# A change to a kernel

A Trainium2 kernel in raw Bass. Each change is traced through the code before it is run; then its result is given, and at the end why.

## The inputs

From the reference program:

~~~python
kernel_name = 'mk_hybrid_d1_jaxref_r8_9e6b59'
~~~

The reference program's inputs, by name, type and shape:

~~~text
L0_attn_a_x: float32 [8, 256, 256]
L0_attn_a_w_qkv: float32 [256, 768]
L0_attn_a_w_out: float32 [256, 256]
L0_attn_a_q_gain: float32 [16]
L0_attn_b_key: float32 [2, 256, 256]
L0_attn_b_value: float32 [2, 256, 256]
L0_attn_b_Wqkv: float32 [768, 256]
L0_attn_b_Wproj: float32 [256, 256]
L0_attn_b_bproj: float32 [256]
L0_ffn_router_w: float32 [256, 64]
L0_ffn_router_bias: float32 [64]
L0_ffn_wg: float32 [64, 256, 64]
L0_ffn_wu: float32 [64, 256, 64]
L0_ffn_wd: float32 [64, 64, 256]
L0_ffn_swg: float32 [2, 256, 256]
L0_ffn_swu: float32 [2, 256, 256]
L0_ffn_swd: float32 [2, 256, 256]
~~~

## The kernel

This version passes the check below. Parts that the changes do not touch are left out, as marked.

~~~python
from contextlib import ExitStack
import numpy as np
import concourse.bass as bass
from concourse import mybir
F32 = mybir.dt.float32
BF16 = mybir.dt.bfloat16
I32 = mybir.dt.int32
U32 = mybir.dt.uint32
ALU = mybir.AluOpType
ACT = mybir.ActivationFunctionType
AX = mybir.AxisListType
P = 128
B, S, D = 8, 256, 256
NT = B * S // P
TB = S // P
GT = 4
GROUPS = NT // GT
KC = D // P
H, HD = 16, 16
VW = 32
E, FF, K = 64, 64, 4
SH = 512
SC = SH // P
# ... lines 24 to 35 left out
EARLY = 6
class Signal:
    def __init__(self, sem, per_run):
        self.sem, self.per_run = sem, per_run
# ... lines 40 to 53 left out
def build(nc, t):
    with ExitStack() as ctx:
        def sb(name, shape, dt=F32):
            return ctx.enter_context(nc.sbuf_tensor(name, shape, dt))
        def signal(name, per_run=0):
            return Signal(ctx.enter_context(nc.semaphore(name)), per_run)
        X = sb("X", [P, NT, D])
# ... lines 61 to 73 left out
        ident = sb("ident", [P, P])
# ... lines 75 to 102 left out
        big = sb("big", [P, 2 * NT * D])
        v_all = big[:, 0:NT * D].rearrange("p (i h d) -> p i h d", i=NT, h=H)
        xn_all = big[:, 0:NT * D].rearrange("p (i d) -> p i d", i=NT)
        xnt_all = big[:, NT * D:].rearrange("p (c n) -> p c n", c=KC)
        y_all = big[:, NT * D:].rearrange("p (i d) -> p i d", i=NT)
# ... lines 108 to 119 left out
        gring = [spill[:, D * i:D * (i + 1)] for i in range(12)] + [tables[:, D * i:D * (i + 1)] for i in range(GRING - 12)]
        tmp = sb("tmp", [P, 8800])
        qr = [tmp[:, 0:1024], tmp[:, 1024:2048]]
        sq = tmp[:, 2048:3072]
        nrm = tmp[:, 3072:3328]
        rinv = tmp[:, 3328:3584]
        qf = [tmp[:, 3584:4608], tmp[:, 4608:5632]]
        res = tmp[:, 5632:6656]
        rt = tmp[:, 6656:7168]
        pt = [at.bitcast(BF16).rearrange("p (s n) -> p s n", s=3) for at in (arena[:, 8192:9728], tmp[:, 7168:8704])]
        prob = [tmp[:, 512 * i:512 * i + 512] for i in range(8)]
        vb = [tmp[:, 4096 + 1024 * i:5120 + 1024 * i].rearrange("p (t h w) -> p t h w", t=TB, h=H) for i in range(3)]
        ot = [tmp[:, 7168 + 256 * i:7424 + 256 * i] for i in range(2)]
        yrow = tmp[:, 7680:8192]
        yt = tmp[:, 8192:8704]
        ytb = [arena[:, 1024 + 512 * i:1536 + 512 * i] for i in range(2)]
        mx = tmp[:, 8704:8736].rearrange("p (t h) -> p t h", h=H)
        hide = sb("hide", [P, 2 * P], BF16)
        masked = sb("masked", [P, 2, 3 * P], BF16)
        rs = tmp[:, 8752:8760]
        rem = tmp[:, 8760:8776]
        nmx = [sb(f"nmx{i}", [P, GT])[:, :] for i in range(2)]
        place_prod = spill[:, 0:1024]
        lb = spill[:, 0:256]
        pairk = spill[:, 256:512].bitcast(BF16).rearrange("p (a n) -> p a n", a=GT)
        slotmap = spill[:, 1024:1280].rearrange("p (i e) -> p i e", i=GT)
        far = spill[:, 1280:1536].rearrange("p (i e) -> p i e", i=GT)
# ... lines 147 to 156 left out
        idxb = spill[:, 2656:2664].bitcast(BF16)
        slotf = spill[:, 2664:2680]
        owner = spill[:, 2680:2684]
        tef = spill[:, 2684:2685]
        cnt_i = spill[:, 2688:2752].bitcast(I32)
# ... lines 162 to 174 stand in the diff
        xdt = [tmp[:, 5120 + 512 * i:5632 + 512 * i].rearrange("p (c n) -> p c n", c=KC) for i in range(4)]
        eh = [tmp[:, 2048 + 128 * i:2176 + 128 * i] for i in range(4)]
        eth = [tmp[:, 3456 + 128 * i:3584 + 128 * i] for i in range(2)]
        eg = [tmp[:, 3712 + 128 * i:3840 + 128 * i] for i in range(2)]
        zero = sb("zero", [P, D])
        ps = [ctx.enter_context(nc.psum_tensor(f"ps{i}", [P, 512], F32)) for i in range(8)]
# ... lines 181 to 205 left out
        lg_read = signal("lg_read", GROUPS)
        xnt_ready, gate = signal("xnt_ready", 8), signal("gate", 4 * B)
        lg_done, nmx_ready, ex_ready = signal("lg_done", GROUPS), signal("nmx_ready", GROUPS), signal("ex_ready", GROUPS)
        topk = signal("topk")
        msk_ready, rank_done, rank_out = signal("msk_ready", GROUPS), signal("rank_done", GROUPS), signal("rank_out", GROUPS)
        cum_ready, rp_ready = signal("cum_ready", GROUPS), signal("rp_ready", NT)
        slot_ready, tef_ready, teT_done, te_ready = signal("slot_ready", 4), signal("tef_ready", 1), signal("teT_done", 1), signal("te_ready", 1)
        zeroed, scattered = signal("zeroed"), signal("scattered", 16 * NT * K)
        gu_done, sth_ready, sga_ready, sg_ready = signal("gu_done", 16), signal("sth_ready", 16), signal("sga_ready", 16), signal("sg_ready", 16)
        sd_done, sx_added = signal("sd_done", 8), signal("sx_added", 8)
# ... lines 216 to 222 left out
        g_in = [signal(f"g_in{i}", 16 * NT * K // GRING) for i in range(GRING)]
        g_used = signal("g_used", NT * K)
        bstat_done, baggr_done = signal("bstat_done"), signal("baggr_done")
        bve_ready, bsd_ready, brstd_ready, stored = signal("bve_ready"), signal("bsd_ready"), signal("brstd_ready"), signal("stored")
        FIRST = ("ident", "wqk0", "wv0")
        SECOND = ("gain", "headsum", "headsel", "rotm", "cs")
        CONSTS = [(cload, "cload"), (ident[:, :], "ident"), (rotm[:, :], "rotm"), (headsum[:, :], "headsum"), (headsel, "headsel"),
# ... lines 230 to 243 left out
        pairk_ready, msum_ready = signal("pairk_ready", GROUPS), signal("msum_ready", GROUPS)
        cum0, cum_half, disp = signal("cum0"), signal("cum_half", GROUPS), signal("disp")
# ... lines 246 to 248 left out
        def barrier(e, name):
            barriers[name] = barriers.get(name, 0) + 1
            e.drain().then_inc(phase_end.sem, 1)
            e.wait_ge(phase_end.sem, 3 * barriers[name])
# ... lines 253 to 266 left out
                for a in range(2):
                    e.dma_start(dn[FF * half:FF * half + FF, :, a, :], down[half, a]).then_inc(fixed_in[i].sem, 16)
        def score_bank(n):
            return ps[(0, 1, 5)[n % 3]]
        def causal(r):
            return r == 0
        def turn_bank(r, b):
            return ps[7] if b >= TB else ps[b if r == 0 else 2 + b]
        def rank_bank(r, g):
            return ps[6] if g else ps[1 if r == 0 else 4]
        @block.sync
        def _(sp):
            source = {name: dst for dst, name in CONSTS}
            def load_x(q):
                sp.dma_start(X[:, q * NT // 4:(q + 1) * NT // 4, :], x_tiles[:, q * NT // 4:(q + 1) * NT // 4, :]).then_inc(x_in[q].sem, 16)
            load_x(0)
# ... lines 283 to 293 left out
            def clear_tiles(b):
                n = NTILE // B
                sp.dma_start(xd.rearrange("(p a) d -> p a d", a=NTILE)[:, bass.ds(b * n, n), :],
                             zero[:, :].rearrange("p (a d) -> p a d", a=1).broadcast_to([P, n, D])).then_inc(zeroed.sem, 16)
            sp.wait_ge(setup_done.sem, 2)
            for r in range(2):
# ... lines 300 to 346 left out
                if r == 0:
                    for b in range(B):
                        n = NTILE // B
                        sp.dma_start(yd.rearrange("(p a) d -> p a d", a=NTILE)[64:, b * n:b * n + n, :],
                                     zero[64:, :].rearrange("p (a d) -> p a d", a=1).broadcast_to([64, n, D])).then_inc(y_zeroed.sem, 16)
                sp.wait_ge(*te_ready(r, 1))
# ... lines 353 to 357 left out
            for i in range(0, NT, TB):
                sp.wait_ge(*g_used(1, (i + TB) * K))
                sp.dma_start(out_tiles[:, i:i + TB, :], X[:, i:i + TB, :]).then_inc(stored.sem, 16)
            sp.wait_ge(stored.sem, 16 * NT // TB)
        @block.gpsimd
        def _(pool):
            pool.memset(mhalf[:, :], -0.5).then_inc(vpad.sem, 1)
            pool.wait_ge(vpad.sem, 1)
            for r in range(2):
# ... lines 367 to 455 left out
                pool.wait_ge(*te_ready(r, 1))
                pool.wait_ge(*scattered(r, 16 * NT * K))
# ... lines 458 to 479 left out
        def _(pe):
            pe.wait_ge(consts_in.sem, 16 * len(FIRST))
            def late_in(run, b, half):
                pe.wait_ge(*sg_ready(run, 2 * b + half))
                for w, bank in ((swg, ps[4]), (swu, ps[5])):
                    for j in range(2):
                        ch = half * 2 + j
# ... lines 487 to 490 left out
            def late_out(run, b):
                pe.wait_ge(*sg_ready(run, 2 * b + 2))
                pe.wait_ge(*sx_added(run, b))
# ... lines 494 to 498 left out
            for r in range(2):
                if r == 1:
                    barrier(pe, "pe")
                def scores(b, h):
# ... lines 503 to 507 left out
                    for tt in range(TB):
                        keys = (tt + 1) * P if causal(r) else S
                        at = tt * P if causal(r) else tt * S
# ... lines 511 to 614 left out
                def turn_group(b, g):
# ... lines 616 to 619 left out
                    for tt in range(TB):
                        mm = pe.transpose(ps[6][:, tt * P:(tt + 1) * P], ot[g % 2][:, tt * P:(tt + 1) * P], ident[:, :])
                    mm.then_inc(oT_done.sem, 1)
                def turn_output(b):
                    pe.wait_ge(*y_ready(r, b * 4 + 4))
                    for tt in range(TB):
                        for c in range(KC):
                            mm = pe.transpose(ps[6][:, c * S + tt * P:c * S + tt * P + P],
                                              yrow[:, tt * D + c * P:tt * D + (c + 1) * P], ident[:, :])
                    mm.then_inc(yT_done.sem, 1)
                def output(b):
                    pe.wait_ge(yt_ready.sem, b + 1)
                    pe.wait_ge(*neg_out(r, min(2 * b + 4, 2 * B)))
                    for tt in range(TB):
                        for c in range(KC):
                            mm = pe.matmul(ps[7][:, tt * D:(tt + 1) * D], yt[:, c * S + tt * P:c * S + tt * P + P],
# ... lines 636 to 645 left out
                def turn_normal(b):
                    pe.wait_ge(*rp_ready(r, b * TB + TB))
                    if b == TB:
                        pe.wait_ge((x_added if r == 0 else x1_added).sem, B)
                    if b > TB:
                        pe.wait_ge(*xnt_ready(r, b))
                    for tt in range(TB):
                        for c in range(KC):
                            mm = pe.transpose(turn_bank(r, b)[:, c * S + tt * P:c * S + tt * P + P],
                                              xn_all[:, b * TB + tt, c * P:(c + 1) * P], ident[:, :])
                    mm.then_inc(rT_done.sem, 1)
                def logits(g):
                    pe.wait_ge(*xnt_ready(r, 2 * g + 2))
                    pe.wait_ge(*lg_read(r, g))
                    pe.wait_ge(*nmx_ready(r, g))
                    pe.wait_ge(*ex_ready(r, g))
                    for a in range(GT):
                        at = a * E
                        for c in range(KC):
                            mm = pe.matmul(ps[5][:, at:at + E], xnt_all[:, c, (g * GT + a) * P:(g * GT + a + 1) * P],
                                           rw[:, c, :], start=(c == 0), stop=(c == KC - 1))
                    mm.then_inc(lg_done.sem, 1)
                def ranks(g):
                    pe.wait_ge(*msk_ready(r, g + 1))
                    pe.wait_ge(*cum_ready(r, g + 1))
                    pe.wait_ge(*rank_out(r, g))
                    for a in range(GT):
                        at = rank_bank(r, g)[:, a * E:(a + 1) * E]
                        pe.matmul(at, ltri, msk[g % 2][:, a * E:(a + 1) * E], start=True, stop=False)
                        for earlier in range(a):
                            pe.matmul(at, onesb, msk[g % 2][:, earlier * E:(earlier + 1) * E], start=False, stop=False)
                        pe.matmul(at, onesb, cum[g % 2], start=False, stop=True)
                    pe.matmul(rank_bank(r, g)[:, GT * E:GT * E + E], onesb, cum[(g + 1) % 2], start=True, stop=True).then_inc(rank_done.sem, 1)
                for s in range(B + 2):
                    first, second, third = s < B, 1 <= s <= B, s >= 2
                    for h in range(H + 1):
# ... lines 682 to 701 left out
                        if s == B and h == 0 and r == 0:
                            pe.wait_ge(*mx_ready(r, B * H))
                            turn_normal(0)
                            turn_normal(1)
                        if s == B and h == 3 and r == 0:
                            logits(0)
                        if s == B + 1 and h == 3 and r == 0:
                            ranks(0)
                if r == 1:
                    def turn_tile(b):
                        pe.wait_ge(yt1_ready.sem, max(b - 1, 0))
                        for tt in range(TB):
                            for c in range(KC):
                                mm = pe.transpose(ps[b % 2][:, c * S + tt * P:c * S + tt * P + P],
                                                  y_all[:, b * TB + tt, c * P:(c + 1) * P], ident[:, :])
                        mm.then_inc(yT1_done.sem, 1)
                    def project_tile(b):
                        pe.wait_ge(yt1_ready.sem, b + 1)
                        pe.wait_ge(x1_added.sem, max(b - 1, 0))
                        for tt in range(TB):
                            for c in range(KC):
                                mm = pe.matmul(ps[6 + b % 2][:, tt * D:(tt + 1) * D], ytb[b % 2][:, c * S + tt * P:c * S + tt * P + P],
# ... lines 724 to 727 left out
                    for b in range(B):
# ... lines 729 to 731 left out
                        if b in (4, 5):
                            turn_normal(b - 4)
                    logits(0)
                def shared_in(s, half):
                    pe.wait_ge(*sg_ready(r, max(2 * s - 1 + half, 0)))
                    pe.wait_ge(*xnt_ready(r, s + 1))
                    if s == 0 and half == 1:
                        pe.wait_ge(*rank_out(r, 1))
                    for w, bank in ((swg, ps[half]), (swu, ps[2 + half])):
                        for j in range(2):
                            ch = half * 2 + j
                            for c in range(KC):
                                mm = pe.matmul(bank[:, j * S:(j + 1) * S], w[:, c, ch * P:(ch + 1) * P],
                                               xnt_all[:, c, s * S:s * S + S], start=(c == 0), stop=(c == KC - 1))
                    mm.then_inc(gu_done.sem, 1)
                def shared_out(s):
                    pe.wait_ge(*sg_ready(r, s * 2 + 2))
# ... lines 749 to 776 stand in the diff
                    for tt in range(2):
                        for c in range(KC):
                            mm = pe.transpose(ps[s % 2][:, c * 2 * P + tt * P:c * 2 * P + tt * P + P],
                                              xpair[s % XRING][:, tt, c * P:(c + 1) * P], ident[:, :])
                    mm.then_inc(eT_done.sem, 1)
# ... lines 782 to 798 left out
                def down(j):
                    m = j // 2
                    w = fixed_d[m % FRING] if j % 2 == 0 else over_d[m % RING]
                    pe.wait_ge(*eh_ready(r, j + 1))
                    pe.wait_ge(*ya_ready(r, j - 1))
                    pe.wait_ge(*yv_ready(r, j - 1))
                    for tt in range(2):
# ... lines 806 to 815 stand in the diff
                    if 2 <= s <= PAIRS:
                        gate_up(s - 2)
                        gate_up(s - 1)
                if r == 1:
                    barrier(pe, "pe")
                    for b in range(EARLY, B):
# ... lines 822 to 825 left out
        def _(act):
            def copy(dst, src):
                return act.activation(dst, src, ACT.Copy)
            for part in range(3):
                for half in range(2):
                    act.dma_start(hot[KR + 8 * part:KR + 8 * part + 8, 8 * half:8 * half + 8], t["ident"][0:8, 0:8]).then_inc(cload_in.sem, 16)
            act.wait_ge(setup_done.sem, 3)
            act.activation(bsd[:, 0:1], epsu, ACT.Sqrt)
            def late_tanh(run, b, half):
                act.wait_ge(*gu_done(run, 2 * b + half + 1))
                act.wait_ge(*sg_ready(run, 2 * b + half - 1))
                act.activation(late_th[half], ps[4][:, :], ACT.Tanh, scale=0.5).then_inc(sth_ready.sem, 1)
            for r in range(2):
                if r == 1:
                    barrier(act, "act")
                def project_step(s, i, has):
# ... lines 842 to 845 left out
                    if has[1]:
                        act.wait_ge(rinv_ready.sem, s - 1)
                        act.wait_ge(ss_done.sem, s)
                        act.activation(nrm, ps[4][:, 0:S], ACT.Sqrt, bias=epsu).then_inc(nrm_ready.sem, 1)
# ... lines 850 to 875 left out
                def normal_rows(b):
# ... lines 877 to 880 left out
                    for tt in range(TB):
                        act.activation(xn[:, tt, :], X[:, b * TB + tt, :], ACT.Identity, bias=bshift[:, tt:tt + 1],
                                       scale=brstd[:, tt:tt + 1]).then_inc(xn_ready.sem, 1)
# ... lines 884 to 887 left out
                def keep_qk(b):
                    act.wait_ge(*res_ready(r, max(b - 1, 0)))
                    for side in range(2):
                        act.wait_ge(*qk_done(r, b * 2 + side + 1))
                        act.activation(qr[b % 2][:, side * 512:(side + 1) * 512], ps[1 + side][:, :], ACT.Copy,
                                       scale=HD ** -0.5 if side == 0 else 1.0).then_inc(qk_raw.sem, 1)
# ... lines 894 to 900 left out
                else:
# ... lines 902 to 906 left out
                    for b in range(B):
# ... lines 908 to 914 left out
                        if b in (1, 2):
                            late_tanh(0, EARLY + 1, b - 1)
# ... lines 917 to 931 left out
                def exponent(b, h):
# ... lines 933 to 936 left out
                    act.activation(prob[h % 8][:, 0:n], ps[2 + h % 2][:, 0:n], ACT.Exp).then_inc(exp_ready.sem, 1)
                def keep_turned(b):
                    act.wait_ge(*rT_done(r, b + 1))
                    copy(xnt_all[:, :, b * S:b * S + S], turn_bank(r, b)[:, :].rearrange("p (c n) -> p c n", c=KC)).then_inc(xnt_ready.sem, 1)
                for s in range(B + 2):
                    first, second, third = s < B, 1 <= s <= B, s >= 2
                    for h in range(H):
# ... lines 944 to 955 left out
                        if s == B and h in (0, 1) and r == 0:
                            keep_turned(h)
                if r == 1:
                    for b in range(B):
                        act.wait_ge(yT1_done.sem, b + 1)
                        act.wait_ge(op1_done.sem, max(b - 1, 0))
                        copy(ytb[b % 2], ps[b % 2][:, :]).then_inc(yt1_ready.sem, 1)
                        if b in (5, 6):
                            keep_turned(b - 5)
                def exponents(g):
                    act.wait_ge(*nmx_ready(r, g + 1))
                    for a in range(GT):
                        at = a * E
                        ins = act.activation(ex[:, g * GT + a, :], ps[5][:, at:at + E], ACT.Exp, bias=nmx[g % 2][:, a:a + 1])
                    ins.then_inc(ex_ready.sem, 1)
# ... lines 971 to 987 stand in the diff
                    copy(xdt[j % 4].rearrange("p c n -> p (c n)"), ps[j % 2][:, :]).then_inc(ext_ready.sem, 1)
                def first_results(j):
                    act.wait_ge(*ed_done(r, j + 1))
                    act.wait_ge(*y_out[j % YRING](r, 16 * (j // YRING)))
                    copy(ypair[j % YRING][:, 0, :], down_bank(j, 0)[:, 0:D]).then_inc(ya_ready.sem, 1)
                def tanh_gate(j):
                    act.wait_ge(*egu_done(r, j + 1))
                    act.wait_ge(*eg_ready(r, j - 1))
                    act.activation(eth[j % 2], ps[2 + j % 2][:, 0:P], ACT.Tanh, scale=0.5).then_inc(eth_ready.sem, 1)
# ... lines 997 to 1015 left out
                if r == 1:
                    barrier(act, "act")
                    for b in range(EARLY, B):
# ... lines 1019 to 1021 left out
        def _(dve):
# ... lines 1023 to 1038 left out
            def variance(run, b):
# ... lines 1040 to 1042 left out
                dve.wait_ge(stat_done.sem, NT + run * NT + b * TB + TB)
                dve.tensor_scalar(ve[:, b * TB:b * TB + TB], mv[:, b * TB:b * TB + TB, 1], EPS_LN, None, ALU.add).then_inc(ve_ready.sem, 1)
            def normalise(b, done):
                for tt in range(TB):
                    at = bass.ds(b * TB + tt, 1)
# ... lines 1048 to 1050 left out
            def combine(run, b, i, terms=range(TB * K)):
                for m in terms:
                    k, tt = m // TB, m % TB
                    dve.wait_ge(*g_in[i * TB * K + m](run, 16 * (b // 2 + 1) if isinstance(b, int) else (b - i + 2) * 8))
                    if k:
                        dve.wait_ge(*g_used(run, b * TB * K + (m - 1)))
                        settle()
                    at = bass.ds(b * TB + tt, 1)
# ... lines 1059 to 1061 left out
            def batch_norm(b):
                dve.wait_ge(*g_used(0, (b + 1) * TB * K))
# ... lines 1064 to 1090 left out
            def late_gate(run, b, half):
                dve.wait_ge(*sth_ready(run, 2 * b + half + 1))
# ... lines 1093 to 1096 left out
                dve.scalar_tensor_tensor(out=late_g[(b - EARLY) % 2][:, 2 * half:2 * half + 2, :].rearrange("p c n -> p (c n)"),
                                         in0=late_th[half], scalar=0.5, in1=ps[5][:, :],
                                         op0=ALU.mult, op1=ALU.mult).then_inc(sg_ready.sem, 1)
            def late_add(run, b):
                dve.wait_ge(*sd_done(run, b + 1))
                xb = X[:, b * TB:b * TB + TB, :]
                dve.tensor_tensor(xb, xb, ps[6][:, :].rearrange("p (t d) -> p t d", t=TB), ALU.add).then_inc(sx_added.sem, 1)
                dve.wait_ge(*sx_added(run, b + 1))
            for r in range(2):
                if r == 1:
                    barrier(dve, "dve")
                def maximum(b, h):
                    bank = score_bank(b * H + h)
                    dve.wait_ge(*s1_done(r, b * H + h + 1))
                    if causal(r):
                        dve.wait_ge(*mx_ready(r, b * H + h - 1))
                        for tt in range(TB):
                            ins = dve.tensor_tensor_reduce(masked[:, h % 2, tt * P:tt * P + tt * P + P], bank[:, tt * P:tt * P + tt * P + P],
                                                           hide[:, P - tt * P:2 * P], -1.0, 3.0e38, ALU.add, ALU.min, mx[:, tt, h:h + 1])
                    else:
                        ins = dve.tensor_reduce(mx[:, 0:TB, h], bank[:, :].rearrange("p (t n) -> p t n", t=TB), AX.X, ALU.max, negate=True)
                    ins.then_inc(mx_ready.sem, 1)
# ... lines 1119 to 1177 left out
                else:
                    late_gate(0, EARLY, 0)
                    for b in range(B):
# ... lines 1181 to 1191 left out
                        combine(0, b, b % 2, range(6, TB * K))
# ... lines 1193 to 1219 left out
                def split_maxima(b, q):
# ... lines 1221 to 1223 left out
                    hi, mid, lo = (mparts[:, q, :, 8 * k:8 * k + 8] for k in range(3))
                    dve.wait_ge(*mx_ready(r, b * H + 8 * q + 8))
                    dve.wait_ge(*mT_done(r, n - 1))
                    dve.tensor_copy(hi, m).then_inc(hi_ready.sem, 1)
                    dve.wait_ge(*hi_ready(r, n + 1))
                    dve.tensor_tensor(left, m, hi, ALU.subtract).then_inc(rem_ready.sem, 1)
# ... lines 1230 to 1232 left out
                    dve.tensor_tensor(lo, left, mid, ALU.subtract).then_inc(lo_ready.sem, 1)
# ... lines 1234 to 1243 left out
                def clear_ranks():
                    dve.memset(cum[0], 0.0).then_inc(cum0.sem, 1)
                    dve.memset(one64, 1.0).then_inc(cum0.sem, 1)
                    dve.memset(limit, float(P)).then_inc(cum0.sem, 1)
                    dve.memset(tiles[1], 0.0).then_inc(cum0.sem, 1)
                    dve.tensor_scalar(old_at, iot[:, :], float(P), None, ALU.mult).then_inc(cum0.sem, 1)
                    dve.wait_ge(cum0.sem, 5 * r + 5)
                    if r == 0:
                        dve.tensor_copy(iotb[:, :], iot[:, :]).then_inc(topk.sem, 1)
                def pick(g):
                    c0 = 1 + 11 * (g + r * GROUPS)
                    lg = ps[5][:, 0:GT * E].rearrange("p (t e) -> p t e", t=GT)
                    ohg = oh[:, g * GT:g * GT + GT, :, :]
                    m = msk[g % 2].rearrange("p (t e) -> p t e", t=GT)
                    dve.wait_ge(*lg_done(r, g + 1))
                    dve.tensor_tensor(lb.rearrange("p (t e) -> p t e", t=GT), lg,
                                      rb[:, :].rearrange("p (a e) -> p a e", a=1).broadcast_to([P, GT, E]), ALU.add).then_inc(topk.sem, 1)
                    dve.wait_ge(*ex_ready(r, g - 1))
                    dve.tensor_reduce(nmx[g % 2], lg, AX.X, ALU.max, negate=True).then_inc(nmx_ready.sem, 1)
                    dve.wait_ge(topk.sem, c0 + 1)
                    for a in range(GT):
                        dve.max(m8[:, 8 * a:8 * a + 8], lb[:, a * E:(a + 1) * E]).then_inc(topk.sem, 1)
                    dve.wait_ge(topk.sem, c0 + 1 + GT)
                    for a in range(GT):
                        dve.max_index(i8[:, 8 * a:8 * a + 8], m8[:, 8 * a:8 * a + 8], lb[:, a * E:(a + 1) * E]).then_inc(topk.sem, 1)
                    dve.wait_ge(topk.sem, c0 + 1 + 2 * GT)
                    picked = i8.rearrange("p (t k) -> p t k", t=GT)[:, :, 0:K]
                    dve.tensor_copy(idxb.rearrange("p (t k) -> p t k", t=GT), picked).then_inc(topk.sem, 1)
                    dve.wait_ge(topk.sem, c0 + 10)
                    dve.tensor_tensor(ohg.rearrange("p t k e -> p (t k) e"),
                                      iotb[:, :].rearrange("p (a e) -> p a e", a=1).broadcast_to([P, GT * K, E]),
                                      idxb.rearrange("p (a o) -> p a o", o=1).broadcast_to([P, GT * K, E]),
                                      ALU.is_equal).then_inc(topk.sem, 1)
                    dve.wait_ge(topk.sem, c0 + 11)
                    oh2 = ohg.rearrange("p t k e -> p t (k e)")
                    dve.tensor_tensor(pairk, oh2[:, :, 0:2 * E], oh2[:, :, 2 * E:4 * E], ALU.add).then_inc(pairk_ready.sem, 1)
                    dve.wait_ge(*pairk_ready(r, g + 1))
                    dve.wait_ge(*rank_done(r, g - 1))
                    dve.tensor_tensor(m, pairk[:, :, 0:E], pairk[:, :, E:2 * E], ALU.add).then_inc(msk_ready.sem, 1)
                    dve.wait_ge(*msk_ready(r, g + 1))
                    dve.sem_inc(lg_read.sem, 1)
                    dve.tensor_tensor(msum, msk[g % 2][:, 0:2 * E], msk[g % 2][:, 2 * E:4 * E], ALU.add).then_inc(msum_ready.sem, 1)
                    dve.wait_ge(*msum_ready(r, g + 1))
                    dve.tensor_tensor(cumh, cum[g % 2], msum[:, 0:E], ALU.add).then_inc(cum_half.sem, 1)
                    dve.wait_ge(*cum_half(r, g + 1))
                    dve.wait_ge(*rank_done(r, g))
                    dve.tensor_tensor(cum[(g + 1) % 2], cumh, msum[:, E:2 * E], ALU.add).then_inc(cum_ready.sem, 1)
                d = [0]
                def link(ins):
                    d[0] += 1
                    ins.then_inc(disp.sem, 1)
                    dve.wait_ge(disp.sem, disp_base[0] + d[0])
                def place(g):
                    now, was = tiles[g % 2], tiles[(g + 1) % 2]
                    end = ends[g % 2]
                    over = lambda table: table.rearrange("p (a e) -> p a e", a=1).broadcast_to([P, GT, E])
                    rank = rank_bank(r, g)[:, 0:GT * E].rearrange("p (i e) -> p i e", i=GT)
                    dve.wait_ge(*rank_done(r, g + 1))
                    link(dve.tensor_scalar(cnt_i, rank_bank(r, g)[:, GT * E:GT * E + E], float(P - 1), None, ALU.add))
                    dve.tensor_tensor(far, rank, over(limit), ALU.is_ge)
                    link(dve.tensor_single_scalar(cnt_i, cnt_i, 7, ALU.arith_shift_right))
                    dve.tensor_tensor(slotmap, rank, over(old_at), ALU.add).then_inc(rank_out.sem, 1)
                    link(dve.tensor_copy(ntf, cnt_i))
                    link(dve.tensor_scalar(now, ntf, -1.0, 0.0, ALU.add, ALU.max))
                    link(dve.tensor_tensor(grown, now, was, ALU.subtract))
                    link(dve.tensor_tensor_scan(end, one64, grown, 0.0 if g == 0 else ends[(g + 1) % 2][:, E - 1:E], ALU.mult, ALU.add))
                    link(dve.tensor_tensor(new_at, end, now, ALU.subtract))
                    link(dve.tensor_scalar(new_at, new_at, float(P), float((E - 1) * P), ALU.mult, ALU.add))
                    link(dve.tensor_tensor(moved, new_at, old_at, ALU.subtract))
                    link(dve.tensor_tensor(far, far, over(moved), ALU.mult))
                    dve.wait_ge(*rank_out(r, g + 1))
                    link(dve.tensor_tensor(slotmap, slotmap, far, ALU.add))
                    for a in range(GT):
                        ins = dve.tensor_tensor(place_prod[:, a * 256:(a + 1) * 256].rearrange("p (k e) -> p k e", k=K), oh[:, g * GT + a, :, :],
                                                slotmap[:, a:a + 1, :].broadcast_to([P, K, E]), ALU.mult)
                    link(ins)
                    link(dve.tensor_reduce(slotf, place_prod.rearrange("p (a e) -> p a e", e=E), AX.X, ALU.add))
                    dve.tensor_copy(slot[:, 4 * g:4 * g + 4, :].rearrange("p i k -> p (i k)"), slotf).then_inc(slot_ready.sem, 1)
                    link(dve.scalar_tensor_tensor(out=grown, in0=grown, scalar=0.0, in1=moved, op0=ALU.is_gt, op1=ALU.mult))
                    dve.tensor_scalar(limit, now, float(P), float(P), ALU.mult, ALU.add)
                    link(dve.tensor_tensor(old_at, old_at, grown, ALU.add))
                    link(dve.tensor_scalar(cmp, end, jcol[:, 0:1], None, ALU.is_le))
                    link(dve.tensor_reduce(owner[:, g:g + 1], cmp, AX.X, ALU.add))
                    dve.wait_ge(*slot_ready(r, g + 1))
                for s in range(B + 2):
                    first, second, third = s < B, 1 <= s <= B, s >= 2
                    for h in range(H):
# ... lines 1331 to 1339 left out
                        if s == B and h == 4 and r == 0:
                            clear_ranks()
                            pick(0)
                        if s == B + 1 and h == 4 and r == 0:
                            place(0)
# ... lines 1345 to 1361 left out
                def name_tiles():
                    link(dve.scalar_tensor_tensor(out=owner[:, 0:3], in0=owner[:, 0:3], scalar=float(E), in1=owner[:, 0:3],
                                                  op0=ALU.is_lt, op1=ALU.mult))
                    dve.tensor_reduce(tef, owner, AX.X, ALU.add).then_inc(tef_ready.sem, 1)
                def share_tiles():
                    dve.wait_ge(*teT_done(r, 1))
# ... lines 1368 to 1370 left out
                    dve.tensor_copy(te[:, :], two[:, :, 0]).then_inc(te_ready.sem, 1)
                def gates(b):
                    c0 = b * 4 + r * (4 * B)
                    ohb = oh[:, b * TB:b * TB + TB, :, :].rearrange("p t k e -> p (t k) e")
                    pr = prod[:, 0:TB * K * E]
                    for tt in range(TB):
                        ins = dve.tensor_tensor(pr[:, tt * K * E:(tt + 1) * K * E].rearrange("p (k e) -> p k e", k=K), ohb[:, tt * K:(tt + 1) * K, :],
                                                ex[:, b * TB + tt:b * TB + tt + 1, :].broadcast_to([P, K, E]), ALU.mult)
                    ins.then_inc(gate.sem, 1)
                    dve.wait_ge(gate.sem, c0 + 1)
                    dve.tensor_reduce(gk, pr.rearrange("p (a e) -> p a e", e=E), AX.X, ALU.add).then_inc(gate.sem, 1)
                    dve.wait_ge(gate.sem, c0 + 2)
                    dve.tensor_reduce(gs, gk.rearrange("p (t k) -> p t k", t=TB), AX.X, ALU.add).then_inc(gate.sem, 1)
                    dve.wait_ge(gate.sem, c0 + 3)
                    dve.reciprocal(gr, gs).then_inc(gate.sem, 1)
                    dve.wait_ge(gate.sem, c0 + 4)
                    dve.tensor_tensor(comb[:, b * TB:b * TB + TB, :], gk.rearrange("p (t k) -> p t k", t=TB),
# ... lines 1388 to 1402 stand in the diff
                    dve.wait_ge(*rp_ready(r, s * TB + TB))
                    xb = X[:, s * TB:s * TB + TB, :]
                    dve.tensor_tensor(xb, xb, ps[4][:, :].rearrange("p (t d) -> p t d", t=TB), ALU.add).then_inc(sx_added.sem, 1)
                if r == 1:
# ... lines 1407 to 1445 stand in the diff
                    dve.scalar_tensor_tensor(out=eg[j % 2], in0=eth[j % 2], scalar=1.0, in1=bank[:, 0:P],
                                             op0=ALU.add, op1=ALU.mult).then_inc(eg_ready.sem, 1)
                    dve.wait_ge(*eg_ready(r, j + 1))
                    dve.wait_ge(*ed_done(r, j - 3))
                    dve.scalar_tensor_tensor(out=eh[j % 4], in0=eg[j % 2], scalar=0.5, in1=bank[:, P:2 * P],
                                             op0=ALU.mult, op1=ALU.mult).then_inc(eh_ready.sem, 1)
                def second_results(j):
                    dve.wait_ge(*ed_done(r, j + 1))
                    dve.wait_ge(*y_out[j % YRING](r, 16 * (j // YRING)))
                    dve.tensor_copy(ypair[j % YRING][:, 1, :], down_bank(j, 1)[:, 0:D]).then_inc(yv_ready.sem, 1)
                for s in range(2, PAIRS + 4, 2):
                    if 4 <= s:
                        second_results(s - 4)
                        second_results(s - 3)
# ... lines 1460 to 1465 stand in the diff
                    combine(r, 0, 0)
                    late_gate(r, EARLY, 1)
                    combine(r, 1, 1)
                    late_add(r, EARLY)
                    late_gate(r, EARLY + 1, 0)
                    combine(r, 2, 0)
                    late_gate(r, EARLY + 1, 1)
                    combine(r, 3, 1)
                    late_add(r, EARLY + 1)
# ... lines 1475 to 1478 left out
def constants():
# ... lines 1480 to 1488 left out
    half = HD // 2
# ... lines 1490 to 1501 left out
    return dict(cload=cload, ident=eye, rotm=rotm, cs=cs, headsum=headsum, headsel=headsel,
# ... lines 1503 to 1505 left out
def layout(v):
# ... lines 1507 to 1509 left out
    w = g["L0_attn_a_w_qkv"].reshape(D, 3, H, HD)[:, :, EVEN_FIRST, :].reshape(D, 3 * D)
    a["wqk0"], a["wv0"] = chunked(w[:, :2 * D]), chunked(w[:, 2 * D:])
    a["wo0"] = chunked(g["L0_attn_a_w_out"].reshape(H, HD, D)[EVEN_FIRST].reshape(D, D))
    a["gain"] = np.repeat(g["L0_attn_a_q_gain"][EVEN_FIRST], HD).reshape(KC, P).T
    w = g["L0_attn_b_Wqkv"].reshape(H, 3, HD, D).transpose(3, 1, 0, 2).reshape(D, 3 * D)
    a["wqk1"], a["wv1"] = chunked(w[:, :2 * D]), chunked(w[:, 2 * D:])
# ... lines 1516 to 1518 left out
    a["swg"] = chunked(g["L0_ffn_swg"].transpose(1, 0, 2).reshape(D, SH))
    a["swu"] = chunked(g["L0_ffn_swu"].transpose(1, 0, 2).reshape(D, SH))
    a["swd"] = chunked(g["L0_ffn_swd"].reshape(SH, D))
# ... lines 1522 to 1538 left out
~~~

## The check

Each version is built for the chip and then run in the instruction-level simulator with its race detector on. The run must end, and the outputs must be finite and agree with the reference within bounds. A version can fail by a data race, a semaphore race, a deadlock, NaN or inf, wrong values, a read of memory that it has not written, or a refusal by the build. The simulator fills memory that was never written with NaN and refuses most reads of bytes that still belong to an earlier tile.

## Change 1, to the kernel above

~~~diff
--- before.py
+++ after.py
@@ -162,13 +162,12 @@
         ntf = spill[:, 2752:2816]
         one64 = spill[:, 2816:2880]
         duo = sb("duo", [1, P])[:, :]
-        gk = tmp[:, 184:192]
-        gs = tmp[:, 192:194]
-        gr = tmp[:, 194:196]
-        ex = tmp[:, 2304:2304 + NT * E].rearrange("p (i e) -> p i e", i=NT)
-        prod = tmp[:, 512:1536]
-        sth = tmp[:, 5120:6144]
-        sg = [tmp[:, 6144 + 1024 * i:7168 + 1024 * i].rearrange("p (c n) -> p c n", c=SC) for i in range(2)]
+        scored = sb("scored", [P, NT * E + TB * K * E + 16])
+        ex = scored[:, 0:NT * E].rearrange("p (i e) -> p i e", i=NT)
+        prod = scored[:, NT * E:NT * E + TB * K * E]
+        gk, gs, gr = (scored[:, NT * E + TB * K * E + a:NT * E + TB * K * E + b] for a, b in ((0, 8), (8, 10), (10, 12)))
+        sth = [tmp[:, at:at + 512] for at in (2560, 3968)]
+        sg = [[tmp[:, at:at + 512].rearrange("p (c n) -> p c n", c=2) for at in pair] for pair in ((4480, 8192), (7168, 7680))]
         late_th = [tmp[:, 2048 + 512 * i:2560 + 512 * i] for i in range(2)]
         late_g = [tmp[:, 3584 + 1024 * i:4608 + 1024 * i].rearrange("p (c n) -> p c n", c=SC) for i in range(2)]
         ypair = [tmp[:, 512 * i:512 * i + 512].rearrange("p (t d) -> p t d", t=2) for i in range(YRING)]
@@ -749,28 +748,43 @@
                     pe.wait_ge(*sx_added(r, s))
                     for tt in range(TB):
                         for ch in range(SC):
-                            mm = pe.matmul(ps[4][:, tt * D:(tt + 1) * D], sg[s % 2][:, ch, tt * P:(tt + 1) * P],
+                            mm = pe.matmul(ps[4][:, tt * D:(tt + 1) * D], sg[s % 2][ch // 2][:, ch % 2, tt * P:(tt + 1) * P],
                                            swd[:, ch, :], start=(ch == 0), stop=(ch == SC - 1))
                     mm.then_inc(sd_done.sem, 1)
-                for s in range(EARLY + 1):
-                    if s < EARLY:
-                        shared_in(s, 0)
-                    if s == 0 and r == 1:
-                        ranks(0)
-                    if s >= 1:
-                        shared_out(s - 1)
-                    if s < EARLY:
-                        shared_in(s, 1)
-                    if s in (0, 1, 2):
-                        turn_normal(2 * s + 2)
-                        turn_normal(2 * s + 3)
-                        logits(s + 1)
-                    if s in (1, 2, 3):
-                        ranks(s)
-                    if s == 5:
-                        pe.wait_ge(*tef_ready(r, 1))
-                        pe.transpose(ps[6][0:1, 3 * P:4 * P], tef, ident[:, :]).then_inc(teT_done.sem, 1)
-                barrier(pe, "pe")
+                def name_turn():
+                    pe.wait_ge(*tef_ready(r, 1))
+                    pe.transpose(ps[6][0:1, 3 * P:4 * P], tef, ident[:, :]).then_inc(teT_done.sem, 1)
+                shared_in(0, 0)
+                turn_normal(2)
+                turn_normal(3)
+                if r == 1:
+                    ranks(0)
+                logits(1)
+                shared_in(0, 1)
+                turn_normal(4)
+                ranks(1)
+                turn_normal(5)
+                logits(2)
+                shared_out(0)
+                shared_in(1, 0)
+                turn_normal(6)
+                shared_in(1, 1)
+                turn_normal(7)
+                ranks(2)
+                logits(3)
+                shared_out(1)
+                shared_in(2, 0)
+                shared_in(2, 1)
+                ranks(3)
+                shared_out(2)
+                shared_in(3, 0)
+                shared_in(3, 1)
+                name_turn()
+                shared_out(3)
+                for s in range(4, EARLY):
+                    shared_in(s, 0)
+                    shared_in(s, 1)
+                    shared_out(s)
                 def turn_rows(s):
                     pe.wait_ge(*xd_in[s % XRING](r, 16 * (s // XRING + 1)))
                     pe.wait_ge(*ext_ready(r, s - 1))
@@ -806,10 +820,16 @@
                         mm = pe.matmul(down_bank(j, tt)[:, 0:D], eh[j % 4][FF * tt:FF * tt + FF, :], w[FF * tt:FF * tt + FF, :],
                                        start=True, stop=True)
                     mm.then_inc(ed_done.sem, 1)
+                pe.wait_ge(*sg_ready(r, 2 * EARLY))
                 for s in range(0, PAIRS + 4, 2):
                     if s < PAIRS:
                         turn_rows(s)
                         turn_rows(s + 1)
+                    if s == 4:
+                        pe.wait_ge(*sx_added(r, EARLY))
+                        pe.wait_ge(*lg_read(r, GROUPS))
+                        pe.wait_ge(*ex_ready(r, GROUPS))
+                        pe.wait_ge(*te_ready(r, 1))
                     if 4 <= s:
                         down(s - 4)
                         down(s - 3)
@@ -971,17 +991,26 @@
                 def shared_tanh(s, half):
                     act.wait_ge(*gu_done(r, s * 2 + half + 1))
                     act.wait_ge(*sg_ready(r, max(s * 2 + half - 1, 0)))
-                    act.activation(sth[:, half * 512:(half + 1) * 512], ps[half][:, :], ACT.Tanh, scale=0.5).then_inc(sth_ready.sem, 1)
+                    act.activation(sth[half], ps[half][:, :], ACT.Tanh, scale=0.5).then_inc(sth_ready.sem, 1)
                 exponents(0)
-                for s in range(EARLY):
+                shared_tanh(0, 0)
+                keep_turned(2)
+                keep_turned(3)
+                shared_tanh(0, 1)
+                exponents(1)
+                keep_turned(4)
+                keep_turned(5)
+                shared_tanh(1, 0)
+                keep_turned(6)
+                shared_tanh(1, 1)
+                keep_turned(7)
+                exponents(2)
+                shared_tanh(2, 0)
+                shared_tanh(2, 1)
+                exponents(3)
+                for s in range(3, EARLY):
                     shared_tanh(s, 0)
-                    if s in (1, 2, 3):
-                        exponents(s)
                     shared_tanh(s, 1)
-                    if s in (0, 1, 2):
-                        keep_turned(2 * s + 2)
-                        keep_turned(2 * s + 3)
-                barrier(act, "act")
                 def keep_rows(j):
                     act.wait_ge(*eT_done(r, j + 1))
                     act.wait_ge(*egu_done(r, j - 3))
@@ -1388,15 +1417,14 @@
                                       gr.rearrange("p (t o) -> p t o", o=1).broadcast_to([P, TB, K]), ALU.mult)
                 def shared_gate(s):
                     for half in range(2):
-                        lo, hi = half * 512, (half + 1) * 512
                         dve.wait_ge(*sth_ready(r, s * 2 + half + 1))
-                        dve.scalar_tensor_tensor(out=sth[:, lo:hi], in0=sth[:, lo:hi], scalar=1.0, in1=ps[half][:, :],
+                        dve.scalar_tensor_tensor(out=sth[half], in0=sth[half], scalar=1.0, in1=ps[half][:, :],
                                                  op0=ALU.add, op1=ALU.mult).then_inc(sga_ready.sem, 1)
                         dve.wait_ge(*sga_ready(r, s * 2 + half + 1))
                         if half == 0:
                             dve.wait_ge(*sd_done(r, max(s - 1, 0)))
-                        dve.scalar_tensor_tensor(out=sg[s % 2][:, 2 * half:2 * half + 2, :].rearrange("p c n -> p (c n)"),
-                                                 in0=sth[:, lo:hi], scalar=0.5, in1=ps[2 + half][:, :],
+                        dve.scalar_tensor_tensor(out=sg[s % 2][half].rearrange("p c n -> p (c n)"),
+                                                 in0=sth[half], scalar=0.5, in1=ps[2 + half][:, :],
                                                  op0=ALU.mult, op1=ALU.mult).then_inc(sg_ready.sem, 1)
                 def add_shared(s):
                     dve.wait_ge(*sd_done(r, s + 1))
@@ -1407,39 +1435,27 @@
                     clear_ranks()
                     pick(0)
                     place(0)
+                pick(1)
                 shared_gate(0)
-                pick(1)
+                place(1)
+                pick(2)
                 shared_gate(1)
                 add_shared(0)
-                place(1)
-                pick(2)
+                place(2)
+                pick(3)
                 shared_gate(2)
                 add_shared(1)
-                place(2)
-                pick(3)
-                shared_gate(3)
-                add_shared(2)
                 place(3)
                 name_tiles()
-                shared_gate(4)
-                add_shared(3)
+                shared_gate(3)
                 share_tiles()
                 disp_base[0] += d[0]
-                gates(0)
-                gates(1)
-                shared_gate(5)
-                add_shared(4)
-                gates(2)
-                gates(3)
-                gates(4)
-                for s in range(6, EARLY):
+                add_shared(2)
+                for s in range(4, EARLY):
                     shared_gate(s)
                     add_shared(s - 1)
-                gates(5)
-                gates(6)
-                gates(7)
                 add_shared(EARLY - 1)
-                barrier(dve, "dve")
+                dve.wait_ge(*ex_ready(r, GROUPS))
                 def gated(j):
                     bank = ps[2 + j % 2]
                     dve.wait_ge(*eth_ready(r, j + 1))
@@ -1460,6 +1476,8 @@
                     if s <= PAIRS:
                         gated(s - 2)
                         gated(s - 1)
+                    if s % 4 == 0 and 8 <= s < 8 + 4 * B:
+                        gates(s // 4 - 2)
                 if r == 1:
                     barrier(dve, "dve")
                     late_gate(r, EARLY, 0)
~~~

### Trace

**Step 1, the diff.**
- Buffers: `ex`, `prod`, `gk`, `gs`, `gr` move from `tmp` to a new `scored`. `sth` and `sg` become pieces of `tmp`.
- PE: new order of `shared_in/out`, `turn_normal`, `ranks`, `logits`; `name_turn`; middle barrier removed. New waits: `sg_ready(2*EARLY)`, and at `s == 4` `sx_added`, `lg_read`, `ex_ready`, `te_ready`.
- ACT: new order, barrier removed, `sth[half]`.
- DVE: `shared_gate` operands, new order, `gates(b)` moved into the expert loop, barrier removed, `ex_ready(GROUPS)` wait.

**Step 2, shapes.** `scored` has 16*64 + 2*4*64 + 16 = 1552 columns, 6208 bytes per partition. `ex` takes 1024. `prod` takes 512, which is exactly `pr = prod[:, 0:TB*K*E]`. `gk` is 8 wide, `gs` 2, `gr` 2. `sg[i][half]` is [P, 2, 256], flattened to 512 against a 512-column bank. PE's `ch // 2`, `ch % 2` with ch 0..3 matches the halves written. Declarations are partly left out, so the SBUF total cannot be formed.

**Step 3, barrier counts.** `e.wait_ge(phase_end.sem, 3 * barriers[name])`: one call per run goes from each of pe, act and dve, so the counts stay equal. A direct `phase_end` wait on SP or Pool could only stand in left-out lines.

**Step 4, do old and new phases overlap in `tmp`?** `sth` is 2560-3072 and 3968-4480. `sg[0]` is 4480-4992 and 8192-8704; `sg[1]` is 7168-8192. Expert buffers: `eh` 2048-2560, `eth` 3456-3712, `eg` 3712-3968, `xdt` 5120-7168, `ypair` from 0 in 512s (YRING unseen; four would end at 2048). The first four are disjoint from `sth`/`sg`, ending exactly at 2560 and 3968. Moreover the first down result needs PE past `s == 4`, behind `sx_added(EARLY)`, so even a longer `ypair` ring comes after `sg` use.

**Step 5, do the new places hit attention data?** `sth[0]` is `prob[5]`; `sth[1]` spans `prob[7]` and `vb[0]`; `sg[0][0]` is in `vb[0]`; `sg[0][1]` is `yt`; `sg[1]` covers `ot` and `yrow`. Their readers are PE matmuls and transposes. ACT writes `sth` only after `gu_done`, attached to a later PE matmul, and the Trainium skill (TensorE) states that MATMULs complete in program order. DVE writes `sg` after `sth_ready`. Closed. `late_th` and `late_g` of run 1 follow the final barrier; those of run 0 precede run 1's shared part.

**Step 6, does the new order deadlock? First trips.**
- `shared_in(0,0)`: sg 0, xnt 1, gives gu 1.
- `turn_normal(3)` needs xnt 3. ACT: `exponents(0)` (nmx 1 from `pick(0)`), `shared_tanh(0,0)` (gu 1), `keep_turned(2)`. Good.
- Run 1 `ranks(0)`: msk 1, cum 1 from `pick(0)`. DVE then leaves `place(0)`.
- `logits(1)`: xnt 4, lg_read 1, nmx 1, ex 1: all available. `shared_in(0,1)` needs rank_out 1, from `place(0)`.
- `ranks(1)` needs `pick(1)`, now before `shared_gate(0)`, which needs lg_done 2. Good.
- `turn_normal(5)` needs xnt 5: ACT `shared_tanh(0,1)` gu 2, `exponents(1)` nmx 2, `keep_turned(4)`. Good.
- `logits(2)`: xnt 6, lg_read 2, ex 2. DVE does `shared_gate(0)`, `place(1)` (rank_done 2), `pick(2)` (lg_done 3).

**Step 7, middle.**
- `shared_out(0)`: sg 2. `shared_in(1,0)`: sg 1. `turn_normal(6)`: xnt 6. ACT then takes gu 3, `keep_turned(6)`, gu 4 from `shared_in(1,1)`, `keep_turned(7)`. `turn_normal(7)` needs xnt 7, given.
- `ranks(2)`: msk 3, rank_out 2 from `place(1)`. `logits(3)`: xnt 8, ex 3 from `exponents(2)`, which needs nmx 3 from `pick(2)`.
- DVE `shared_gate(1)`: sth 4; `add_shared(0)`: sd 1; `place(2)`: rank_done 3; `pick(3)`: lg_done 4, ex 2.
- `shared_out(1)`: sg 4, sx 1. `shared_in(2,*)`: sg 3, 4. `ranks(3)`: rank_out 3. `shared_gate(2)`: sth 6 precedes `exponents(3)` on ACT, and `pick(3)` is already past.

**Step 8, last trips.** `shared_out(2)`: sg 6, sx 2 from `add_shared(1)`. `shared_in(3,*)`: sg 5, 6. `name_turn` needs tef from `name_tiles`, after `place(3)` (rank_done 4). `shared_gate(3)` needs gu 8, issued before `name_turn`; `share_tiles` gets teT. `shared_out(3)` needs sx 3, from `add_shared(2)`. For s = 4: sg 7 and 8, then sg 10, with `shared_gate(4)` before `add_shared(3)`, then sx 4. For s = 5 likewise sg 12, sx 5. The chain ends with `add_shared(5)`, sx 6.

**Step 9, reuse inside the shared part.** `shared_tanh(s,half)` waits sg `2s+half-1`, exactly the previous gate on that `sth`. `sg[s%2]` is rewritten after sd `s-1`, covering `shared_out(s-2)`. ps7 turns wait `xnt_ready(r,b)`. ps6 ranks wait `rank_out(g)`. The run 1 rank bank ps4 is read by `place(0)` before `shared_gate(0)` on DVE, and `shared_out(0)` waits sg 2. `lb` and `place_prod` alias, but the `slotf` `link` waits before the next `pick`.

**Step 10, PSUM across the lost barrier.** Expert transposes write ps0/1 and gate outputs read ps2/3. `pe.wait_ge(*sg_ready(r, 2 * EARLY))` = 12 covers DVE's last reads; ACT's tanh reads precede those gates through `sth_ready`. `down_bank` is left out. If it uses ps4-7: ps4 is covered by sx 6, ps5 by `lg_read(4)` and `ex_ready(4)`, ps6 by `te_ready`, and ps7 by xnt 8 already awaited in `logits(3)`.

**Step 11, moved `gates`.** `s` = 8, 12, ..., 36 gives b = 0..7, in order, so `c0 = b*4 + r*32` still matches. PAIRS must be at least 34 for s = 36; its value is left out, though 64 experts plus overflow tiles suggest it is larger. `ex` is guarded by `dve.wait_ge(*ex_ready(r, GROUPS))`. In run 1, ACT rewrites `ex` after the run barrier. `comb` is consumed by `combine` past a later barrier with drain.

**Step 12, does `oh` survive until s = 36?** Its place is left out. SP and Pool never joined this barrier, and their later writes to DRAM-fed rings are unchanged; the freshly exposed compute writes are the printed `tmp` ones. `oh` holds 16*4*64 entries, 2048 columns if BF16, and no such gap remained in `tmp` beside the old `prod`, `ex`, `sth`, `sg`. Gathers into `gring` fetch down results, whose later DVE copies follow `gates(7)`. Nothing printed breaks it.

**Step 13, weighing.** No fault follows from the printed lines. The riskiest new access is expert PSUM writing without the barrier, closed by the `sg_ready` wait and the four waits at `s == 4`. Remaining risk lies in unseen SBUF totals, `down_bank`, PAIRS and storage of `oh`. The forecast is a pass.

Verdict before the run: it passes the check (chance of passing: 80 in 100).

### Result

The version passed the check. It also gave the right result on a Trainium2 chip.

## Why change 1 passed

A near version failed with a data race:

~~~text
PsumBankConflict: PSUM bank conflict (core 0): PE WRITE(ps5) and the earlier DVE READ(ps5) both use PSUM bank 5, partitions 0-31, and nothing orders them: the earlier instruction is DVE instruction #911 and engine PE is only synchronized with DVE instructions through #885.
Prior Instruction I-19725 : DVE TensorReduce wait:S[ex_ready]>=1 out=[dt.float32@nmx0_set:[[4, 128], [1, 4]]] in=[dt.float32@ps5_set:[[512, 128], [64, 4], [1, 64]]] op=AluOpType.max axis=AxisListType.X negate=True  update:S[nmx_ready]++1
[cut]
~~~

From that version to this one:

~~~diff
--- before.py
+++ after.py
@@ -272,6 +272,4 @@
         def turn_bank(r, b):
             return ps[7] if b >= TB else ps[b if r == 0 else 2 + b]
-        def logit_bank(g):
-            return ps[5][:, g % 2 * GT * E:(g % 2 + 1) * GT * E]
         def rank_bank(r, g):
             return ps[6] if g else ps[1 if r == 0 else 4]
@@ -658,11 +656,11 @@
                 def logits(g):
                     pe.wait_ge(*xnt_ready(r, 2 * g + 2))
-                    pe.wait_ge(*lg_read(r, max(g - 1, 0)))
-                    pe.wait_ge(*nmx_ready(r, max(g - 1, 0)))
-                    pe.wait_ge(*ex_ready(r, max(g - 1, 0)))
+                    pe.wait_ge(*lg_read(r, g))
+                    pe.wait_ge(*nmx_ready(r, g))
+                    pe.wait_ge(*ex_ready(r, g))
                     for a in range(GT):
                         at = a * E
                         for c in range(KC):
-                            mm = pe.matmul(logit_bank(g)[:, at:at + E], xnt_all[:, c, (g * GT + a) * P:(g * GT + a + 1) * P],
+                            mm = pe.matmul(ps[5][:, at:at + E], xnt_all[:, c, (g * GT + a) * P:(g * GT + a + 1) * P],
                                            rw[:, c, :], start=(c == 0), stop=(c == KC - 1))
                     mm.then_inc(lg_done.sem, 1)
@@ -773,6 +771,6 @@
                 shared_in(1, 1)
                 turn_normal(7)
+                ranks(2)
                 logits(3)
-                ranks(2)
                 shared_out(1)
                 shared_in(2, 0)
@@ -989,5 +987,5 @@
                     for a in range(GT):
                         at = a * E
-                        ins = act.activation(ex[:, g * GT + a, :], logit_bank(g)[:, at:at + E], ACT.Exp, bias=nmx[g % 2][:, a:a + 1])
+                        ins = act.activation(ex[:, g * GT + a, :], ps[5][:, at:at + E], ACT.Exp, bias=nmx[g % 2][:, a:a + 1])
                     ins.then_inc(ex_ready.sem, 1)
                 def shared_tanh(s, half):
@@ -1284,5 +1282,5 @@
                 def pick(g):
                     c0 = 1 + 11 * (g + r * GROUPS)
-                    lg = logit_bank(g).rearrange("p (t e) -> p t e", t=GT)
+                    lg = ps[5][:, 0:GT * E].rearrange("p (t e) -> p t e", t=GT)
                     ohg = oh[:, g * GT:g * GT + GT, :, :]
                     m = msk[g % 2].rearrange("p (t e) -> p t e", t=GT)
~~~

The easy place to break is `ps[5]`. Every `logits(g)` overwrites it after DVE's `pick(g-1)` and ACT's `exponents(g-1)` have read it. Here `logits(g)` waits `lg_read(r, g)`, `nmx_ready(r, g)` and `ex_ready(r, g)`, so both readers of group g-1 have finished. For `logits(3)` the counts are 3, 3 and 3 in run 0.

The near version split the bank by `logit_bank(g)` into two halves and waited only for `max(g - 1, 0)`, which protects the same half but not the bank. The message's reduce waits `ex_ready` at 1, which in run 0 fits `pick(2)`. The message does not name the write, but the order leaves only `logits(3)`: `pick(2)` starts after `logits(2)` through `lg_done`, and `ranks(2)`, which comes right after `logits(3)` there, already waits for `pick(2)`. That call needed only `nmx_ready` 2 and stood before `ranks(2)`. In the new order `ranks(2)` comes first and waits `msk_ready` 3, a further guard against the DVE reader. It does not cover ACT's `exponents(2)`; the `ex_ready` wait does.

The deciding rule is in the Trainium skill's PSUM page: two engines on one bank and quadrant collide even at disjoint columns. The message agrees. The rest of the new order does not deadlock, because each wait is met by an earlier or independent increment, as the counts for `rank_out`, `xnt_ready`, `sg_ready` and `sx_added` show.

The trace in hindsight. The forecast was right. Steps 6 and 7 decided it by following the queues without a cycle; step 10 closed `ps[5]` for the expert phase.

The bank's reuse between groups was only counted for progress; step 9, on reuse, never tests it as a race.

Step 11's "PAIRS must be at least 34" does not follow from the range alone, since `range(2, PAIRS + 4, 2)` reaches 36 with 33. It holds because the loops take pairs two at a time: with 33, `down(32)` would wait for an `eh_ready` that `gated` never gives.

Step 12 is false in "whose later DVE copies follow `gates(7)`" if taken for all copies: `second_results` starts at s = 4, and `gates(7)` comes at s = 36.

Steps 2, 3, 10, 11 and 12 lean on left-out lines: the SBUF total, `phase_end` users, `down_bank`, PAIRS and the place of `oh`. The pass settles these for the build and simulator, and the chip run gave the right result.

To carry over. When PE, ACT and DVE calls around a shared PSUM bank are reordered or its columns split in halves, check that each PE write waits for every other engine's last read of the whole bank, not just of its own half.
